# A change to a kernel

A Trainium2 kernel in raw Bass. Each change is traced through the code before it is run; then its result is given, and at the end why.

## The inputs

From the reference program:

~~~python
kernel_name = 'mk_flamingo_gated_d2_seqx_r8_daa9d4'
~~~

The reference program's inputs, by name, type and shape:

~~~text
x: float32 [16, 64, 256]
ctx_2048: float32 [16, 64, 256]
g_xattn: float32 [2]
g_ffn: float32 [2]
L0_xattn_ln_w: float32 [256]
L0_xattn_ln_b: float32 [256]
L0_xattn_wq: float32 [2048, 256]
L0_xattn_wq_scale: float32 []
L0_xattn_q_in_scale: float32 [256]
L0_xattn_wqx: float32 [2048, 256]
L0_xattn_wqx_scale: float32 []
L0_xattn_qx_in_scale: float32 [256]
L0_xattn_wk: float32 [1024, 256]
L0_xattn_wk_scale: float32 []
L0_xattn_k_in_scale: float32 [256]
L0_xattn_wv: float32 [1024, 256]
L0_xattn_wv_scale: float32 []
L0_xattn_v_in_scale: float32 [256]
L0_xattn_w_kv_x: float32 [2048, 256]
L0_xattn_qln_w: float32 [128]
L0_xattn_qln_b: float32 [128]
L0_xattn_kln_w: float32 [128]
L0_xattn_kln_b: float32 [128]
L0_xattn_qxln_w: float32 [128]
L0_xattn_qxln_b: float32 [128]
L0_xattn_kxln_w: float32 [128]
L0_xattn_kxln_b: float32 [128]
L0_xattn_wproj: float32 [256, 4096]
L0_xattn_proj_w_scale: float32 []
L0_xattn_proj_in_scale: float32 []
L0_xattn_proj_smooth: float32 [4096]
L0_ffn_router_w: float32 [32, 256]
L0_ffn_w_gate: float32 [32, 256, 96]
L0_ffn_w_up: float32 [32, 256, 96]
L0_ffn_w_down: float32 [32, 96, 256]
L1_xattn_gamma: float32 []
L1_ffn_gate_W_packed: int32 [2048, 128]
L1_ffn_gate_scales: float32 [2048, 8]
L1_ffn_up_W_packed: int32 [2048, 128]
L1_ffn_up_scales: float32 [2048, 8]
L1_ffn_down_W_packed: int32 [256, 1024]
L1_ffn_down_scales: float32 [256, 64]
~~~

## The kernel

This version passes the check below. Parts that the changes do not touch are left out, as marked.

~~~python
from contextlib import ExitStack
import numpy as np
import concourse.bass as bass
from concourse import mybir
ALU = mybir.AluOpType
ACT = mybir.ActivationFunctionType
AX = mybir.AxisListType
F32 = mybir.dt.float32
F32R = mybir.dt.float32r
BF16 = mybir.dt.bfloat16
U16 = mybir.dt.uint16
FP8 = mybir.dt.float8e4
I32 = mybir.dt.int32
P = 128
BATCH, SEQ, HID = 16, 64, 256
TOKENS = BATCH * SEQ
# ... lines 17 to 30 left out
def keep_busy(nc, k, bank, count):
    for _ in range(count):
        nc.tensor.matmul(k.ps[:, bank, :].rearrange("p (r n) -> p r n", r=4), k.ident[:],
                         k.ident[:].unsqueeze(1).broadcast_to([P, 4, P]), start=True, stop=True)
# ... lines 35 to 63 left out
def gated_attention(nc, k, a):
    x, ident, vec, ps = k.x, k.ident, k.vec, k.ps
    with ExitStack() as st:
# ... lines 67 to 91 left out
        qT = sb("qT", [P, 2, BATCH, HPG, SEQ], F32)
# ... lines 93 to 116 left out
        PROJ, S_BANK, PT_BANK, CAT_BANK = 0, 4, 5, 6
# ... lines 118 to 131 left out
        def _(sp):
# ... lines 133 to 151 left out
        def _(pe):
            mm = nc.tensor.matmul
            def project(h, i):
# ... lines 155 to 164 left out
                for bank, col, width, kind, wcol in ((0, 0, 256, 0, 0), (0, 256, 256, 1, 256), (1, 0, 128, 2, 512),
# ... lines 166 to 171 left out
                    for j, (c, left, w) in enumerate(steps):
                        last = mm(ps[:, first + bank, col:col + width], left[:, c, tokens], w[:, c, wcol:wcol + width],
                                  start=(j == 0), stop=(j == len(steps) - 1))
                last.then_inc(s["proj_ready"], 1)
            def turn_tile(h, i):
                n, bank = 4 * h + i, PROJ + 2 * (i % 2)
                pe.wait_ge(s["normed"], n + 1)
                for j in range(4):
                    last = nc.tensor.transpose(ps[:, bank, j * P:j * P + P], qn[:, i % 2, j, :], ident[:])
                last.then_inc(s["tq_ready"], 1)
                for j in range(2):
                    last = nc.tensor.transpose(ps[:, bank + 1, j * P:j * P + P], qn[:, i % 2, 4 + j, :], ident[:])
                last.then_inc(s["tk_ready"], 1)
            def scores(u, r):
# ... lines 186 to 192 left out
                for b in range(8):
                    batch = 8 * (u % 2) + b
                    for head in range(HPG):
                        last = mm(ps[SEQ * head:SEQ * head + SEQ, S_BANK, b * SEQ:b * SEQ + SEQ], qT[:, r, batch, head, :],
# ... lines 197 to 206 left out
            def values(u, r):
# ... lines 208 to 212 left out
                elif u < LAST:
# ... lines 214 to 217 left out
                for pair in range(4):
                    for b in range(2):
                        rows = slice(64 * b, 64 * b + 64)
                        last = mm(ps[:, cat_bank(u, r) + b, pair * P:pair * P + P], v_rows[rows, u % 3, pair, col:col + HD],
# ... lines 222 to 224 left out
            def outputs(u):
                pe.wait_ge(s["catq_ready"], 2 * u + 2)
                pe.wait_ge(s["wp_lo_done"], u // 2 + 1)
                for j in range(2):
                    for q in range(2):
                        t = 2 * j + q
                        steps = [(f, w) for f in range(2 * HPG) for w in (wp_hi, wp_lo)]
                        for n, (f, w) in enumerate(steps):
                            last = mm(ps[:, out_bank(u) + j, q * HID:q * HID + HID],
# ... lines 234 to 236 left out
            def last_outputs(r):
# ... lines 238 to 242 left out
                for t in range(4):
                    steps = [(h, w) for h in range(HPG) for w in (wp_hi, wp_lo)]
                    for n, (h, w) in enumerate(steps):
                        last = mm(ps[:, LAST_BANKS[t], 0:HID], catq_of(LAST)[:, r, h, t * P:t * P + P], w[:, HPG * r + h, :],
# ... lines 247 to 302 left out
        def _(act):
# ... lines 304 to 315 left out
            def squares(h, i):
# ... lines 317 to 321 left out
                for j in range(6):
                    bank = PROJ + 2 * (i % 2) + j // 4
                    last = nc.scalar.activation(square[:, i % 2, j, :], ps[:, bank, (j % 4) * P:(j % 4) * P + P], ACT.Square,
# ... lines 325 to 443 left out
        def _(pool):
# ... lines 445 to 487 left out
        def _(dve):
# ... lines 489 to 525 left out
            def normalise(h, i):
                n, bank = 4 * h + i, PROJ + 2 * (i % 2)
# ... lines 528 to 530 left out
                nc.vector.tensor_tensor(qn[:, i % 2, 0:4, :], ps[:, bank, :].rearrange("p (h d) -> p h d", h=4),
                                        rstd[:, i % 2, 0:4].unsqueeze(2).broadcast_to([P, 4, HD]), ALU.mult)
                dve.wait_ge(s["v_copied"], n + 1)
                nc.vector.tensor_tensor(qn[:, i % 2, 4:6, :], ps[:, bank + 1, 0:256].rearrange("p (h d) -> p h d", h=2),
# ... lines 535 to 577 left out
            def add_to_rows(first, count):
                rows = x[:, first:first + count, :].rearrange("p t o -> p (t o)")
                nc.vector.scalar_tensor_tensor(rows, acc[:, first:first + count, :].rearrange("p t o -> p (t o)"), out_scale[:, 0:1],
# ... lines 581 to 623 left out
                if ahead and h % 2 == 1:
                    weights_low(g + 1, 0)
                if is_unit(h - 2):
                    quantise(h - 2, 1)
                if is_unit(h - 1):
                    shift(h - 1, 1)
                if here:
                    normalise(h, 2)
                if is_unit(h - 2):
                    add_outputs(h - 2, 0)
                if here:
                    normalise(h, 3)
                if is_unit(h - 2):
                    add_outputs(h - 2, 1)
                if here:
                    queries(h, 2)
                if ahead and h % 2 == 1:
                    weights_low(g + 1, 1)
                if ahead and h % 2 == 0:
                    sum_weights(g + 1, 1)
                    centre_weights(g + 1, 1)
                if h % 2 == 1 and h < LAST:
                    output_weights_low(g)
                if is_unit(h - 1) and h < LAST:
                    totals(h - 1, 1)
                if h == 0:
                    quantise_rows(3)
                if is_unit(h - 1) and h < LAST:
                    quantise(h - 1, 0)
            row_stats(nc, dve, x, stats, mv, s["stats_done"], 0, ready=lambda n: (s[f"x_in{n // 4}"], 16))
            dve.wait_ge(s["v_in"], 16)
            nc.vector.reciprocal(r_in[:], vec[:, V_IN:V_IN + 8]).then_inc(s["params_ready"], 1)
            nc.vector.reciprocal(r_smooth[:], vec[:, V_SMOOTH:V_SMOOTH + 2 * HEADS].rearrange("p (a h) -> p a h", a=2)
                                 ).then_inc(s["params_ready"], 1)
            for t in range(4):
                nc.vector.tensor_scalar(w_scale[:, CH * t:CH * t + CH], vec[:, V_IN + CH * t:V_IN + CH * t + CH],
                                        vec[:, S_WQ + t:S_WQ + t + 1], None, ALU.mult).then_inc(s["params_ready"], 1)
            row_scale(nc, dve, x, h_rows, mv, row_std, s["row_std_done"], 1, s["row_normed"])
            for c in range(CH):
                sum_weights(0, c)
                centre_weights(0, c)
            quantise_rows(0)
            for c in range(CH):
                weights_low(0, c)
            for c in range(CH):
                dve.wait_ge(s["c_high"], c + 1)
                nc.vector.tensor_tensor(ctx_lo[:, c, :], ctx_in[:, c, :], ctx_hi[:, c, :].bitcast(F32), ALU.subtract
                                        ).then_inc(s["c_low"], 1)
            quantise_rows(1)
            dve.wait_ge(s["acc_zeroed"], 1)
            for h in range(UNITS):
                step(h)
            tail()
class TurnedNorm:
    def __init__(self, nc, k, st, name, interleaved):
        sb = lambda n, shape, dt: st.enter_context(nc.sbuf_tensor(name + n, shape, dt))
        sem = lambda n: st.enter_context(nc.semaphore(name + n))
        self.nc, self.k, self.interleaved = nc, k, interleaved
        self.h = sb("h", [P, TILES, HID], F32)
        self.stats = sb("stats", [P, TILES, 6], F32)
        self.mv = sb("mv", [P, TILES, 2], F32)
        self.rstd = sb("rstd", [P, TILES], F32)
        self.stats_done, self.rstd_step, self.normed, self.turned, self.high, self.low = [
            sem(n) for n in ("stats_done", "rstd_step", "row_normed", "rows_turned", "h_high", "h_low")]
    def vector_stats(self, dve, halves=(0, 1)):
        row_stats(self.nc, dve, self.k.x, self.stats, self.mv, self.stats_done, 0, halves=halves)
    def gpsimd(self, pool, halves=(0, 1)):
        row_rstd(self.nc, pool, self.mv, self.rstd, self.k.half_neg, self.stats_done, 0, self.rstd_step, 0, halves)
    def vector_rows(self, dve, halves=(0, 1)):
        row_scale(self.nc, dve, self.k.x, self.h, self.mv, self.rstd, self.rstd_step, 0, self.normed, halves)
    def vector_low(self, dve):
        nc, k = self.nc, self.k
        for j in range(2 * CH):
            half, c = divmod(j, CH)
            cols = slice(half * 512, half * 512 + 512)
            dve.wait_ge(self.high, j + 1)
            nc.vector.tensor_tensor(k.hT_lo[:, c, cols], k.ps[:, j, :], k.hT_hi[:, c, cols].bitcast(F32), ALU.subtract
                                    ).then_inc(self.low, 1)
    def tensor(self, pe):
        nc, k = self.nc, self.k
# ... lines 704 to 710 stand in the diff
                src = rows.rearrange("p (j c) -> p c j", c=CH)[:, c, :] if self.interleaved else rows[:, c * P:c * P + P]
                last = nc.tensor.transpose(k.ps[:, j, t * P:t * P + P], src, k.ident[:])
            last.then_inc(self.turned, 1)
    def scalar(self, act):
        nc, k = self.nc, self.k
        for j in range(2 * CH):
            half, c = divmod(j, CH)
            act.wait_ge(self.turned, j + 1)
            nc.scalar.copy(k.hT_hi[:, c, half * 512:half * 512 + 512], k.ps[:, j, :]).then_inc(self.high, 1)
C_HEADS, C_DIM, C_PARTS = 8, 8, 4
C_ROWS = C_DIM * C_PARTS
C_GROUP = P // C_ROWS
class Context:
    def __init__(self, nc, k, a, st):
        sb = lambda n, shape, dt: st.enter_context(nc.sbuf_tensor("context_" + n, shape, dt))
        self.nc, self.k, self.a = nc, k, a
        self.rows = sb("rows", [P, TILES, HID], F32)
        self.split = sb("split", [P, BATCH, HID], F32R)
        self.turned = sb("turned", [P, CH, TOKENS], F32)
        self.spread_in = sb("spread_in", [P, 4, P], F32)
        self.minus_in = sb("minus_in", [P, 2, P], F32)
        self.spread = sb("spread", [P, 4, P], F32R)
        self.minus = sb("minus", [P, 2, P], F32R)
        self.mx = sb("mx", [P, CH, P], F32)
        self.vmask = sb("vmask", [P, 2, CH, C_HEADS, C_ROWS], F32)
        self.gain = sb("gain", [P, 1], F32)
        self.gain_ready = st.enter_context(nc.semaphore("context_gain_ready"))
        self.values_scaled = st.enter_context(nc.semaphore("context_values_scaled"))
        self.rows_in, self.spread_arrived, self.minus_arrived, self.turned_in, self.high, self.zeroed = [
            st.enter_context(nc.semaphore("context_" + n))
            for n in ("rows_in", "spread_arrived", "minus_arrived", "turned_in", "high", "zeroed")]
    def sync(self, sp):
        a = self.a
        sp.dma_start(self.rows[:], a["ctx"].rearrange("b s d -> (b s) d").rearrange("(n p) d -> p n d", p=P)).then_inc(self.rows_in, 16)
        sp.dma_start(self.spread_in[:], a["spread"]).then_inc(self.spread_arrived, 16)
        sp.dma_start(self.minus_in[:], a["minus"]).then_inc(self.minus_arrived, 16)
        sp.dma_start(self.turned[:], a["ctxT"]).then_inc(self.turned_in, 16)
    def scalar(self, act, par):
        act.wait_ge(self.rows_in, 16)
        split_high(self.nc.scalar.copy, self.split, self.rows, 0, TILES, self.high, (par,))
    def scalar_constants(self, act):
        act.wait_ge(self.spread_arrived, 16)
        self.nc.scalar.copy(self.spread[:], self.spread_in[:])
        act.wait_ge(self.minus_arrived, 16)
        self.nc.scalar.copy(self.minus[:], self.minus_in[:])
    def vector(self, dve, par):
        dve.wait_ge(self.high, par + 1)
        split_low(self.nc, self.split, self.rows, 0, TILES, None, (par,))
    def vector_gain(self, dve):
        k = self.k
        self.nc.vector.tensor_scalar(self.gain[:], k.vec[:, S_GAMMA:S_GAMMA + 1], k.gain[:, 1:2], None, ALU.mult).then_inc(self.gain_ready, 1)
    def scalar_values(self, act):
        act.wait_ge(self.turned_in, 16)
        act.wait_ge(self.gain_ready, 1)
        flat = self.turned[:].rearrange("p c t -> p (c t)")
        self.nc.scalar.activation(flat, flat, ACT.Copy, scale=self.gain[:, 0:1]).then_inc(self.values_scaled, 1)
    def gpsimd(self, pool):
        nc = self.nc
        nc.gpsimd.memset(self.vmask[:], 0.0).then_inc(self.zeroed, 1)
        nc.gpsimd.memset(self.mx[:], 0.0)
        pool.wait_ge(self.zeroed, 1)
        for par in range(2):
            for head in range(C_HEADS):
                col = 2 * C_DIM + head // 2 % 2
                nc.gpsimd.memset(self.vmask[:, par, :, head, col:col + 1], 1.0)
def split_high(copy, split, rows, first, last, done, pars=(0, 1)):
    for par in pars:
        dst = split[0:64].rearrange("p (n b) f -> p n b f", b=2)[:, first:last, par]
        copy(dst, rows[64 * par:64 * par + 64, first:last]).then_inc(done, 1)
def split_low(nc, split, rows, first, last, done, pars=(0, 1)):
    for par in pars:
        pairs = split[:].rearrange("p (n b) f -> p n b f", b=2)[:, first:last, par]
        low = nc.vector.tensor_tensor(pairs[64:128], rows[64 * par:64 * par + 64, first:last], pairs[0:64].bitcast(F32), ALU.subtract)
        if done is not None:
            low.then_inc(done, 1)
class Router:
    def __init__(self, nc, k, a, st):
        sb = lambda n, shape, dt: st.enter_context(nc.sbuf_tensor("route_" + n, shape, dt))
        self.nc, self.k, self.a = nc, k, a
        E = EXPERTS
# ... lines 791 to 870 left out
class FourBitWeights:
    WALL = 6 * 2 * P
    def __init__(self, nc, k, a, st):
# ... lines 874 to 876 left out
        self.w_hi = sb("w_hi", [P, 2, self.WALL], F32R)
# ... lines 878 to 880 left out
        self.spread = sb("spread", [P, 3, HID], U16)
# ... lines 882 to 884 left out
        self.s = {n: st.enter_context(nc.semaphore("ffn_" + n))
                  for n in ("w_in0", "w_in1", "unpack", "w_ready", "w_hi_done", "w_lo_done")}
# ... lines 887 to 892 left out
    def unpack(self, dve, j, b, step, free):
        nc, s, base = self.nc, self.s, 4 * (2 * j + b)
        if step == 0:
# ... lines 896 to 899 left out
            nc.vector.scalar_tensor_tensor(self.spread[:], c, 4, c, ALU.logical_shift_left, ALU.bitwise_or).then_inc(s["unpack"], 1)
        elif step == 1:
            dve.wait_ge(s["unpack"], base + 1)
            nc.vector.tensor_scalar(self.mag[:], self.spread[:], 2, 0x1C1C, ALU.logical_shift_left, ALU.bitwise_and).then_inc(s["unpack"], 1)
        elif step == 2:
            dve.wait_ge(s["unpack"], base + 1)
            nc.vector.tensor_scalar(self.sign[:], self.spread[:], 4, 0x8080, ALU.logical_shift_left, ALU.bitwise_and).then_inc(s["unpack"], 1)
        elif step == 3:
# ... lines 908 to 935 left out
    def scalar_ahead(self, act):
        act.wait_ge(self.s["w_ready"], 2)
        act.wait_ge(self.s["w_hi_done"], 1)
        self.nc.scalar.copy(self.w_hi[:, 1, :], self.w_all[:, 1, :]).then_inc(self.s["w_hi_done"], 1)
    def gpsimd_high(self, pool, pieces):
        if 0 in pieces:
            pool.wait_ge(self.s["w_ready"], 1)
        for n in pieces:
            cols = slice(n * LOW_PIECE, n * LOW_PIECE + LOW_PIECE)
            last = self.nc.gpsimd.tensor_copy(self.w_hi[:, 0, cols], self.w_all[:, 0, cols])
        if self.WALL // LOW_PIECE - 1 in pieces:
            last.then_inc(self.s["w_hi_done"], 1)
    def gpsimd_low(self, pool, pieces):
        pool.wait_ge(self.s["w_hi_done"], 1)
        for n in pieces:
            cols = slice(n * LOW_PIECE, n * LOW_PIECE + LOW_PIECE)
            last = self.nc.gpsimd.tensor_tensor(self.w_lo[:, 0, cols], self.w_all[:, 0, cols], self.w_hi[:, 0, cols].bitcast(F32),
                                                ALU.subtract)
        if self.WALL // LOW_PIECE - 1 in pieces:
            last.then_inc(self.s["w_lo_done"], 1)
    def gpsimd_ahead(self, pool):
        self.turn.gpsimd(pool, halves=(0,))
def gated_mlp(nc, k, a, name, moe, gain):
    NBLK = 3 if moe else 2
    STEPS = 8
    WG, WD = NBLK * P, NBLK * HID
    WALL = 2 * CH * WG + WD
    ps, x, ident = k.ps, k.x, k.ident
    func = ACT.Silu if moe else ACT.Gelu_apprx_tanh
    G_BANK, U_BANK, R_BANK, OUT = 0, 1, 2, 4
    with ExitStack() as st:
        sb = lambda n, shape, dt: st.enter_context(nc.sbuf_tensor(name + n, shape, dt))
        sem = lambda n: st.enter_context(nc.semaphore(name + n))
        if moe:
            w_all = sb("w_all", [P, 2, WALL], F32)
            w_hi = sb("w_hi", [P, 2, WALL], F32R)
            w_lo = sb("w_lo", [P, 2, WALL], F32R)
            pick = sb("pick", [3 * EXPERTS, 2, NBLK * P], BF16)
        else:
            w_all, w_hi, w_lo = k.ffn.w_all, k.ffn.w_hi, k.ffn.w_lo
        zero = sb("zero", [P, 512], BF16)
        act_g = sb("act_g", [P, 2, 512], F32)
        inner = sb("inner", [P, 2, 512], F32)
        in_hi = sb("in_hi", [P, 2, 512], F32R)
        in_lo = sb("in_lo", [P, 2, 512], F32R)
        outT = sb("outT", [P, CH, TOKENS], F32)
        turn = TurnedNorm(nc, k, st, name, interleaved=False) if moe else k.ffn.turn
        router = Router(nc, k, a, st) if moe else None
        s = {n: sem(n) for n in ("pick_in0", "pick_in1", "zeroed", "g_ready", "act_done", "u_ready",
                                 "gated", "r_ready", "inner_done", "in_hi_done", "in_lo_done", "d_done", "out_copied", "turned", "x_updated", "stored")}
        s.update({n: sem(n) for n in ("w_in0", "w_in1", "w_hi_done", "w_lo_done")} if moe else k.ffn.s)
        block = st.enter_context(nc.Block())
        used = "gated" if moe else "inner_done"
        @block.sync
        def _(sp):
            def load(j, b, free):
                if free:
                    sp.wait_ge(s["w_lo_done" if moe else "w_ready"], 2 * j + b - 1)
                if moe:
                    sp.dma_start(w_all[:, b, :], a["experts"][2 * j + b]).then_inc(s[f"w_in{b}"], 16)
                    if free:
                        sp.wait_ge(s["r_ready"], 2 * NBLK * (2 * j + b - 1))
                    sp.dma_start(pick[:, b, :], a["pick"][2 * j + b]).then_inc(s[f"pick_in{b}"], 16)
                else:
                    k.ffn.load(sp, j, b)
            if moe:
                router.sync(sp)
                load(0, 0, False)
                load(0, 1, False)
                k.context.sync(sp)
            with sp.Fori(1, STEPS // 2) as j:
                load(j, 0, True)
                load(j, 1, True)
            if not moe:
                out_rows = k.out.rearrange("b s d -> (b s) d").rearrange("(n p) d -> p n d", p=P)
                for q in range(TILES // 2):
                    sp.wait_ge(s["x_updated"], q + 1)
                    sp.dma_start(out_rows[:, 2 * q:2 * q + 2, :], x[:, 2 * q:2 * q + 2, :]).then_inc(s["stored"], 16)
                sp.wait_ge(s["stored"], 16 * (TILES // 2))
        @block.gpsimd
        def _(pool):
            nc.gpsimd.memset(zero[:], 0.0).then_inc(s["zeroed"], 1)
            def low(j, b, free):
                pool.wait_ge(s["w_hi_done"], 2 * j + b + 1)
                for piece in range(0, WALL, LOW_PIECE):
                    cols = slice(piece, piece + LOW_PIECE)
                    last = nc.gpsimd.tensor_tensor(w_lo[:, b, cols], w_all[:, b, cols], w_hi[:, b, cols].bitcast(F32), ALU.subtract)
                last.then_inc(s["w_lo_done"], 1)
            if moe:
                turn.gpsimd(pool)
                low(0, 0, False)
                low(0, 1, False)
                k.context.gpsimd(pool)
            else:
                turn.gpsimd(pool, halves=(1,))
                low(0, 1, False)
            with pool.Fori(1, STEPS // 2) as j:
                low(j, 0, True)
                low(j, 1, True)
# ... lines 1035 to 1041 stand in the diff
                mm(ps[:, OUT + o, :], zero[:, 0:P], zero[:], start=True, stop=False, skip_group_check=True)
            def half_block(j, b, blk, half, first=False):
                v = 2 * NBLK * (2 * j + b) + 2 * blk + half
                tokens = slice(half * 512, half * 512 + 512)
                if blk == 0 and half == 0:
                    pe.wait_ge(s["w_lo_done"], 2 * j + b + 1)
                for sem_free, sem_ready, bank, base in (("act_done", "g_ready", G_BANK, 0), (used, "u_ready", U_BANK, CH * WG)):
                    if not first:
                        pe.wait_ge(s[sem_free], v)
                    steps = [(c, w, h) for c in range(CH) for w, h in ((w_hi, k.hT_hi), (w_lo, k.hT_hi), (w_hi, k.hT_lo))]
                    for n, (c, w, h) in enumerate(steps):
                        col = base + c * WG + blk * P
                        last = mm(ps[:, bank, :], w[:, b, col:col + P], h[:, c, tokens], start=(n == 0), stop=(n == len(steps) - 1))
                    last.then_inc(s[sem_ready], 1)
                if moe:
                    if blk == 0 and half == 0:
                        pe.wait_ge(s[f"pick_in{b}"], 16 * (j + 1))
                    if first:
                        router.tensor_turn(pe)
                        pe.wait_ge(router.rw_copied, 1)
                    else:
                        pe.wait_ge(s["inner_done"], v)
                    mm(ps[:, R_BANK, :], pick[:, b, blk * P:blk * P + P], k.rwT[:, tokens], start=True, stop=True
                       ).then_inc(s["r_ready"], 1)
            def down(j, b, blk, half):
                v = 2 * NBLK * (2 * j + b) + 2 * blk + half
                pe.wait_ge(s["in_lo_done"], v + 1)
                for o in range(CH):
                    for w, h in ((w_hi, in_hi), (w_lo, in_hi), (w_hi, in_lo)):
                        col = 2 * CH * WG + blk * HID + o * P
                        last = mm(ps[:, OUT + 2 * o + half, :], w[:, b, col:col + P], h[:, half, :],
                                  start=False, stop=False, skip_group_check=True)
                last.then_inc(s["d_done"], 1)
            def steps(j, first):
                for b in range(2):
                    for blk in range(NBLK):
                        for half in range(2):
                            n = (b * NBLK + blk) * 2 + half
                            half_block(j, b, blk, half, first=first and n == 0)
                            if n > 0:
                                down(j, (n - 1) // (2 * NBLK), (n - 1) // 2 % NBLK, (n - 1) % 2)
                            elif not first:
                                down(j - 1, 1, NBLK - 1, 1)
            pe.wait_ge(turn.low, 2 * CH)
            if moe:
                router.tensor_logits(pe)
            steps(0, True)
            with pe.Fori(1, STEPS // 2) as j:
                steps(j, False)
            down(STEPS // 2 - 1, 1, NBLK - 1, 1)
            for j in range(2 * CH):
                half, o = divmod(j, CH)
                pe.wait_ge(s["out_copied"], j + 1)
                for t in range(4 * half, 4 * half + 4):
                    bank = t // 2
                    last = nc.tensor.transpose(ps[:, bank, (t % 2) * HID + o * P:(t % 2) * HID + o * P + P],
                                               outT[:, o, t * P:t * P + P], ident[:])
                    if o == CH - 1 and t % 2:
                        last.then_inc(s["turned"], 1)
        @block.scalar
        def _(act):
            def high(j, b, free):
                if moe:
                    act.wait_ge(s[f"w_in{b}"], 16 * (j + 1))
                else:
                    act.wait_ge(s["w_ready"], 2 * j + b + 1)
                if free:
                    act.wait_ge(s["d_done"], 2 * NBLK * (2 * j + b - 1))
                nc.scalar.copy(w_hi[:, b, :], w_all[:, b, :]).then_inc(s["w_hi_done"], 1)
            def unit(j, b, blk, half, first):
                v = 2 * NBLK * (2 * j + b) + 2 * blk + half
                act.wait_ge(s["g_ready"], v + 1)
                if not first:
                    act.wait_ge(s[used], v - 1)
                nc.scalar.activation(act_g[:, half, :], ps[:, G_BANK, :], func).then_inc(s["act_done"], 1)
            def inner_high(j, b, blk, half, first):
                v = 2 * NBLK * (2 * j + b) + 2 * blk + half
                act.wait_ge(s["inner_done"], v + 1)
                if not first:
                    act.wait_ge(s["d_done"], v - 1)
                nc.scalar.copy(in_hi[:, half, :], inner[:, half, :]).then_inc(s["in_hi_done"], 1)
            def steps(j, first):
                for b in range(2):
                    for blk in range(NBLK):
                        for half in range(2):
# ... lines 1127 to 1129 left out
                            elif not first:
                                inner_high(j - 1, 1, NBLK - 1, 1, False)
                            unit(j, b, blk, half, first and n < 2)
                            if moe and first and n == 0:
                                router.scalar_copy(act)
                            if n == 1 and (moe or not first):
                                high(j, 1, not first)
                            if moe and first and n in (2, 4):
                                k.context.scalar(act, n // 2 - 1)
                            if moe and first and n == 6:
                                k.context.scalar_constants(act)
                            if moe and first and n == 8:
# ... lines 1142 to 1144 left out
            if moe:
# ... lines 1146 to 1162 left out
        def _(dve):
            def unit(j, b, blk, half, first):
# ... lines 1165 to 1169 left out
                if moe:
# ... lines 1171 to 1179 left out
            def steps(j, first):
                for b in range(2):
                    for blk in range(NBLK):
                        for half in range(2):
                            n = (b * NBLK + blk) * 2 + half
                            unit(j, b, blk, half, first and n < 2)
                            if moe and first and n in (4, 8):
                                k.context.vector(dve, n // 4 - 1)
                            if not moe and not (isinstance(j, int) and j == STEPS // 2 - 1) and n % (2 * NBLK) > 0:
                                for step in range(2 * (n % (2 * NBLK)) - 2, 2 * (n % (2 * NBLK))):
                                    k.ffn.unpack(dve, j + 1, b, step, True)
            if moe:
# ... lines 1192 to 1197 left out
            else:
                k.ffn.vector_last_stats(dve)
# ... lines 1200 to 1210 left out
def mixture_of_experts(nc, k, a):
    k.context_stack = ExitStack()
    k.context = Context(nc, k, a, k.context_stack)
    with ExitStack() as st:
# ... lines 1215 to 1218 left out
        gated_mlp(nc, k, a, "moe_", moe=True, gain=2)
def nvfp4_mlp(nc, k, a):
    with ExitStack() as st:
# ... lines 1222 to 1224 left out
        gated_mlp(nc, k, a, "ffn_", moe=False, gain=3)
    k.late_stack.close()
    k.context_stack.close()
def channel_attention(nc, k, a):
    x, ident, vec, ps = k.x, k.ident, k.vec, k.ps
    k.late_stack = ExitStack()
    k.ffn = FourBitWeights(nc, k, a, k.late_stack)
    with ExitStack() as st:
# ... lines 1233 to 1238 left out
        split = sb("split", [P, BATCH, HID], F32R)
        c_split, cT = k.context.split, k.context.turned
        spread, minus, mx, vmask = k.context.spread, k.context.minus, k.context.mx, k.context.vmask
# ... lines 1242 to 1246 left out
        weighed = sb("weighed", [P, HID], F32)
        part = sb("part", [P, HID], F32)
        s = {n: sem(n) for n in ("stats_done", "rstd_step", "row_normed", "h_high", "rest_high", "h_low", "rest_low",
                                 "a_ready", "a_taken", "b_ready", "b_taken", "pv_done", "values_set",
                                 "out_taken", "inverted", "scaled", "turned_back", "weighed")}
        A_BANK, B_BANK, OUT_BANK = 0, 4, 7
        PAIRS = C_HEADS // 2
        FIRST_TILES = 2
        block = st.enter_context(nc.Block())
        def a_use(b, what):
            return (PAIRS + 1) * b + what
        TURN = PAIRS
        b_use = {}
        for b, group in ((0, 0), (0, 1), (1, 0), (1, 1)):
            b_use["rows", b, group] = len(b_use)
        for b in range(BATCH):
            for kind, what in (("rows", 0), ("head", 0), ("head", 1), ("head", 2), ("head", 3), ("head", 4), ("head", 5),
                               ("rows", 1), ("head", 6), ("head", 7)):
                if kind == "head":
                    b_use[kind, b, what] = len(b_use)
                elif b + 2 < BATCH:
                    b_use[kind, b + 2, what] = len(b_use)
        def cut(head):
            group, j = divmod(head, C_GROUP)
            return group, slice(C_ROWS * j, C_ROWS * j + C_ROWS)
        def scale_rows(engine, b, t):
            to, rows = slice(64 * (b % 2), 64 * (b % 2) + 64), slice(64 * t, 64 * t + 64)
            dst = weighed[to, :].rearrange("p (b r t d) -> p t b r d", r=2, t=2, d=C_DIM)[:, t]
            src = turned[rows, b % 2].rearrange("p (b h r d) -> p h b r d", h=2, r=2, d=C_DIM)[:, 0]
            return engine.tensor_tensor(dst, src, inv[rows, b % 2].unsqueeze(3).broadcast_to([64, HID // 32, 2, C_DIM]), ALU.mult)
        @block.sync
        def _(sp):
            k.ffn.load(sp, 0, 0)
            k.ffn.load(sp, 0, 1)
        @block.tensor
        def _(pe):
            mm = nc.tensor.matmul
            def replicate(b, group):
                n = b_use["rows", b, group]
                if n >= 3:
                    pe.wait_ge(s["b_taken"], n - 2)
                if 2 <= b < 2 * FIRST_TILES and group == 0:
                    pe.wait_ge(s["h_low"], b // 2 * 2 + 2)
                elif b >= 2 * FIRST_TILES and group == 0 and b % 4 == 0:
                    pe.wait_ge(s["rest_low"], b // 2)
                for which, src in enumerate((split, c_split)):
                    last = mm(ps[:, B_BANK + n % 3, which * HID:which * HID + HID], spread[:, 2 * group + which, :], src[:, b, :],
                              start=True, stop=True)
                last.then_inc(s["b_ready"], 1)
            def row_scores(b, pair):
                n = a_use(b, pair)
                if pair % 2 == 0:
                    pe.wait_ge(s["b_taken"], b_use["rows", b, pair // 2] + 1)
                if n >= 2:
                    pe.wait_ge(s["a_taken"], n - 1)
                for qt in range(CH):
                    for e in range(2):
                        group, rows = cut(2 * pair + e)
                        last = mm(ps[:, A_BANK + 2 * (n % 2) + e, qt * HID:qt * HID + HID], qk_rows[rows, b % 3, group, 0, qt * P:qt * P + P],
                                  qk_rows[rows, b % 3, group, 1, :], start=True, stop=True)
                last.then_inc(s["a_ready"], 1)
            def turn_maxima(b):
                n = a_use(b, TURN)
                pe.wait_ge(s["a_taken"], n)
                for qt in range(CH):
                    last = nc.tensor.transpose(ps[:, A_BANK + 2 * (n % 2), qt * P:qt * P + P], mx[:, qt, :], ident[:])
                last.then_inc(s["a_ready"], 1)
            def column_scores(b, pair):
                n = b_use["head", b, 2 * pair]
                if pair == 0:
                    pe.wait_ge(s["a_taken"], a_use(b, TURN) + 1)
                for e in range(2):
                    pe.wait_ge(s["b_taken"], n + e - 2)
                    group, rows = cut(2 * pair + e)
                    mm(ps[:, B_BANK + (n + e) % 3, :].rearrange("p (c n) -> p c n", c=CH), minus[rows, group, :],
                       mT[rows, b % 2, :].unsqueeze(1).broadcast_to([C_ROWS, CH, HID]), start=True, stop=False)
                for c in range(CH):
                    for e in range(2):
                        group, rows = cut(2 * pair + e)
                        last = mm(ps[:, B_BANK + (n + e) % 3, c * HID:c * HID + HID], qk_rows[rows, b % 3, group, 1, c * P:c * P + P],
# ... lines 1327 to 1335 stand in the diff
                    pe.wait_ge(s["values_set"], b + 1)
                    if b > 0:
                        pe.wait_ge(s["out_taken"], b)
                for c in range(CH):
                    for quarter in range(4):
                        t, e = divmod(quarter, 2)
                        last = mm(ps[32 * quarter:32 * quarter + 32, OUT_BANK, 0:HID], vmask[:, b % 2, c, 2 * turn + t + 4 * e, :],
                                  probs[:, 4 * turn + quarter, c * HID:c * HID + HID],
                                  start=(turn == 0 and c == 0), stop=(turn == 1 and c == CH - 1))
                last.then_inc(s["pv_done"], 1)
            keep_busy(nc, k, OUT_BANK, 8)
            pe.wait_ge(s["h_low"], 2)
            replicate(0, 0)
            replicate(0, 1)
            row_scores(0, 0)
            replicate(1, 0)
            row_scores(0, 1)
            replicate(1, 1)
            for pair in range(2, PAIRS):
                row_scores(0, pair)
                spare(5)
            turn_maxima(0)
            row_scores(1, 0)
            for b in range(BATCH):
                if b + 2 < BATCH:
                    replicate(b + 2, 0)
                if b + 1 < BATCH:
                    row_scores(b + 1, 1)
                column_scores(b, 0)
                if b > 0:
                    weigh(b - 1, 1)
                else:
                    spare(4)
                if b + 1 < BATCH:
# ... lines 1370 to 1378 stand in the diff
                if b + 2 < BATCH:
                    replicate(b + 2, 1)
                weigh(b, 0)
                if b == 0:
                    spare(6)
                column_scores(b, 3)
                if b + 1 < BATCH:
# ... lines 1386 to 1392 stand in the diff
                n = b_use["rows", b, group]
                act.wait_ge(s["b_ready"], n + 1)
                nc.scalar.copy(qk_rows[:, b % 3, group].rearrange("p w n -> p (w n)"), ps[:, B_BANK + n % 3, :]).then_inc(s["b_taken"], 1)
            def exponent(b, head):
                n = b_use["head", b, head]
                act.wait_ge(s["b_ready"], n + 1)
                if b > 0 and head % 4 == 0:
                    act.wait_ge(s["pv_done"], 2 * (b - 1) + head // 4 + 1)
                nc.scalar.activation(probs[:, head, :], ps[:, B_BANK + n % 3, :], ACT.Exp, scale=float(C_DIM) ** -0.5
                                     ).then_inc(s["b_taken"], 1)
            for t in range(FIRST_TILES):
                act.wait_ge(s["row_normed"], t + 1)
                split_high(nc.scalar.copy, split, h, t, t + 1, s["h_high"])
            for b in range(2):
                for group in range(2):
                    take_rows(b, group)
            for b in range(BATCH):
                if b + 2 < BATCH:
                    take_rows(b + 2, 0)
                for head in range(6):
                    exponent(b, head)
                if b + 2 < BATCH:
                    take_rows(b + 2, 1)
                for head in range(6, C_HEADS):
                    exponent(b, head)
            k.ffn.scalar_ahead(act)
        @block.gpsimd
        def _(pool):
            def values(b):
                if b >= 2:
                    pool.wait_ge(s["pv_done"], 2 * (b - 1))
                flat = vmask[:, b % 2].rearrange("p c h m -> p c (h m)")
                for head in range(C_HEADS):
                    col = head * C_ROWS + head // 2 % 2 * C_DIM
                    src = cT[:, :, 64 * b + head * C_DIM:64 * b + head * C_DIM + C_DIM]
                    last = nc.gpsimd.tensor_copy(flat[:, :, col:col + C_DIM], src)
                last.then_inc(s["values_set"], 1)
            def scale_values(b):
                pool.wait_ge(s["inverted"], b + 1)
                pool.wait_ge(s["values_set"], min(b + 3, BATCH))
                if b >= 2:
                    pool.wait_ge(s["turned_back"], b // 2)
                for t in range(2):
                    scale_rows(nc.gpsimd, b, t).then_inc(s["scaled"], 1)
                    pool.wait_ge(s["scaled"], 2 * b + t + 1)
            def add_values(i):
                pool.wait_ge(s["turned_back"], i + 1)
                nc.gpsimd.tensor_tensor(x[:, i, :], x[:, i, :], part[:], ALU.add).then_inc(s["weighed"], 1)
                pool.wait_ge(s["weighed"], i + 1)
            row_rstd(nc, pool, mv, rstd, k.half_neg, s["stats_done"], 0, s["rstd_step"], 0)
            pool.wait_ge(k.context.values_scaled, 1)
            values(0)
            values(1)
            pool.wait_ge(s["row_normed"], TILES)
            for par in range(2):
                pool.wait_ge(*((s["values_set"], 2) if par == 0 else (s["rest_high"], 1)))
                dst = split[0:64].rearrange("p (n b) f -> p n b f", b=2)[:, FIRST_TILES:TILES, par]
                nc.gpsimd.tensor_copy(dst, h[64 * par:64 * par + 64, FIRST_TILES:TILES]).then_inc(s["rest_high"], 1)
            pool.wait_ge(s["rest_high"], 2)
            for b in range(2, BATCH):
                values(b)
                if b > 2 and b % 2 == 0:
                    add_values(b // 2 - 2)
                scale_values(b - 2)
                if 9 <= b <= 10:
                    k.ffn.gpsimd_high(pool, range(2 * (b - 9), 2 * (b - 9) + 2))
                if 11 <= b <= 12:
                    k.ffn.gpsimd_low(pool, range(2 * (b - 11), 2 * (b - 11) + 2))
            add_values(TILES - 2)
            scale_values(BATCH - 2)
            k.ffn.gpsimd_ahead(pool)
        @block.vector
        def _(dve):
            def maxima(b, pair):
                n = a_use(b, pair)
                dve.wait_ge(s["a_ready"], n + 1)
                group, j = divmod(2 * pair, C_GROUP)
                dst = mx[:].rearrange("p q (j r) -> p j q r", j=C_GROUP)[:, j:j + 2, :, group]
                bank = A_BANK + 2 * (n % 2)
                nc.vector.tensor_reduce(dst, ps[:, bank:bank + 2, :].rearrange("p e (q l) -> p e q l", q=CH), AX.X, ALU.max
                                        ).then_inc(s["a_taken"], 1)
            def take_maxima(b):
                n = a_use(b, TURN)
                dve.wait_ge(s["a_ready"], n + 1)
                nc.vector.tensor_copy(mT[:, b % 2], ps[:, A_BANK + 2 * (n % 2), 0:HID]).then_inc(s["a_taken"], 1)
            def turn_values(b):
# ... lines 1479 to 1481 left out
                nc.vector.transpose(turned[:, b % 2], ps[:, OUT_BANK, 0:HID]).then_inc(s["out_taken"], 1)
# ... lines 1483 to 1507 left out
            for b in range(BATCH):
                if b + 1 < BATCH:
# ... lines 1510 to 1512 left out
                if b + 1 < BATCH:
                    maxima(b + 1, 2)
                if b == BATCH - 1:
                    k.ffn.vector_stats_ahead(dve, s["weighed"])
                if b > 0:
                    turn_values(b - 1)
                if b + 1 < BATCH:
# ... lines 1520 to 1525 left out
                elif b < 15:
                    k.ffn.unpack(dve, 0, (b - 3) // 6, (b - 3) % 6, False)
                if b + 1 < BATCH:
                    take_maxima(b + 1)
                if b + 2 < BATCH:
                    maxima(b + 2, 0)
            k.ffn.vector_ahead(dve, s["weighed"])
            turn_values(BATCH - 1)
            invert(BATCH - 1)
            last_scale(BATCH - 1)
# ... lines 1536 to 1548 left out
        k.ps = ctx.enter_context(nc.psum_tensor("ps", [P, 8, 512], F32))
# ... lines 1550 to 1563 left out
def lay_out(inputs):
# ... lines 1565 to 1574 left out
    spread = np.zeros((P, 2, 2, P), np.float32)
    for group in range(2):
        for which, low in enumerate((product % 2, product // 2)):
            source = 64 * low + (2 * group + head // 2 + C_GROUP * (head % 2)) * C_DIM + channel
            spread[source, group, which, row] = 1.0
    arrays["spread"] = spread.reshape(P, 4, P)
# ... lines 1581 to 1600 left out
def kernel(**inputs):
# ... lines 1602 to 1606 left out
    out = nc.dram_tensor("out_0", (BATCH, SEQ, HID), F32, kind="ExternalOutput").ap()
# ... lines 1608 to 1610 left out
~~~

## The check

Each version is built for the chip and then run in the instruction-level simulator with its race detector on. The run must end, and the outputs must be finite and agree with the reference within bounds. A version can fail by a data race, a semaphore race, a deadlock, NaN or inf, wrong values, a read of memory that it has not written, or a refusal by the build. The simulator fills memory that was never written with NaN and refuses most reads of bytes that still belong to an earlier tile.

## Change 1, to the kernel above

~~~diff
--- before.py
+++ after.py
@@ -704,7 +704,9 @@
         for j in range(2 * CH):
             half, c = divmod(j, CH)
             if self.interleaved and j == CH:
-                keep_busy(nc, k, 7, 2)
+                pe.wait_ge(k.ffn.s["w_hi_done"], 1)
+                for _ in range(7):
+                    nc.tensor.matmul(k.ps[:, 7, :], k.ffn.w_hi[:, 0, 0:P], k.ffn.w_hi[:, 0, 0:512], start=True, stop=True)
             pe.wait_ge(self.normed, 4 * half + 4)
             for t in range(4):
                 rows = self.h[:, half * 4 + t, :]
@@ -1035,7 +1037,8 @@
         @block.tensor
         def _(pe):
             mm = nc.tensor.matmul
-            keep_busy(nc, k, G_BANK, 5 if moe else 2)
+            if moe:
+                keep_busy(nc, k, G_BANK, 5)
             turn.tensor(pe)
             pe.wait_ge(s["zeroed"], 1)
             for o in range(2 * CH):
@@ -1327,9 +1330,9 @@
                                   qk_rows[rows, b % 3, group, 0, :], start=False, stop=(c == CH - 1))
                         if c == CH - 1:
                             last.then_inc(s["b_ready"], 1)
-            def spare(count):
+            def spare(count, bank=OUT_BANK):
                 for _ in range(count):
-                    mm(ps[:, OUT_BANK, HID:2 * HID], spread[:, 0, :], c_split[:, 0, :], start=False, stop=False, skip_group_check=True)
+                    mm(ps[:, bank, HID:2 * HID], spread[:, 0, :], c_split[:, 0, :], start=False, stop=False, skip_group_check=True)
             def weigh(b, turn):
                 pe.wait_ge(s["b_taken"], b_use["head", b, 4 * turn + 3] + 1)
                 if turn == 0:
@@ -1370,9 +1373,13 @@
                     row_scores(b + 1, 2)
                 if b == 0:
                     spare(4)
+                elif b == BATCH - 1:
+                    spare(4, A_BANK)
                 column_scores(b, 1)
                 if b == 0:
                     spare(4)
+                elif b == BATCH - 1:
+                    spare(4, A_BANK)
                 if b + 1 < BATCH:
                     row_scores(b + 1, 3)
                 column_scores(b, 2)
@@ -1386,7 +1393,9 @@
                     turn_maxima(b + 1)
                 if b + 2 < BATCH:
                     row_scores(b + 2, 0)
+            spare(8, A_BANK)
             weigh(BATCH - 1, 1)
+            spare(12, A_BANK)
         @block.scalar
         def _(act):
             def take_rows(b, group):
~~~

### Trace

1. The diff, hunk by hunk.
   - `TurnedNorm.tensor`, at `j == CH` when `interleaved`: two `keep_busy` calls into bank 7 become `pe.wait_ge(k.ffn.s["w_hi_done"], 1)` and seven F32R matmuls, reading `w_hi[:, 0, 0:P]` and `w_hi[:, 0, 0:512]` and writing `ps[:, 7, :]`.
   - `gated_mlp` tensor block: the `keep_busy` into `G_BANK` (bank 0) stays for moe and vanishes for the ffn.
   - `spare` gains `bank=OUT_BANK` and writes `ps[:, bank, HID:2 * HID]`.
   - At `b == BATCH - 1`, `spare(4, A_BANK)` comes twice, before and after `column_scores(b, 1)`.
   - After the loop, `spare(8, A_BANK)` and `spare(12, A_BANK)` surround `weigh(BATCH - 1, 1)`. `A_BANK` is 0.

2. Can the new wait on `w_hi_done` hang? `gated_mlp` builds the moe turn with `interleaved=False`, so the branch is skipped there, where `k.ffn` does not exist yet. For the ffn, `turn` is `k.ffn.turn`; its constructor line is left out. If it is not interleaved, the new code never runs. If it is, the increments are needed: `gpsimd_high` runs in `channel_attention` at b = 9 with pieces 0, 1 and at b = 10 with pieces 2, 3. The increment fires when `WALL // LOW_PIECE - 1` is in the pieces. `LOW_PIECE` is not printed; four pieces of `WALL` = 6*2*128 = 1536 give 384, so piece 3 raises the semaphore to 1. `scalar_ahead` then waits for 1 and raises it to 2. Both happen in the block before the ffn block. The semaphore keeps its value across blocks, because the ffn's `low(0, 1, False)` waits for 2 and only `scalar_ahead` gives that before any `high`. The wait is met on arrival.

3. Can different increments meet that wait? Value 1 can come only from Pool: Activation's first increment sits behind `act.wait_ge(self.s["w_hi_done"], 1)`. Later increments only raise it, and no clear appears. The order of increments is fixed.

4. Are the bytes read by the seven matmuls written, and left alone until read? Columns 0:512 of buffer 0 lie in pieces 0 and 1 and are covered before piece 3. Completion of only the last piece is signalled, but each Pool core works its own share in instruction order, and completion needs all eight cores, so the earlier pieces are in. The next writer of `w_hi[:, 0, :]` is Activation's `high(1, 0, True)`, which waits for `d_done >= 2 * NBLK * (2 * 1 + 0 - 1)` = 4. `d_done` is raised by `down`, which the tensor queue issues after `turn.tensor(pe)`, and the Trainium skill's TensorE page says that matmuls complete in program order. Middle and last trips (j = 2, 3) wait for 12 and 20, later still. The overwrite is therefore held behind the reads.

5. Are the operands legal? Stationary is [128, 128] F32R, moving [128, 512] F32R, output 512 fp32, exactly one 2 KiB bank. `half_block` already uses the same kind: `w_hi` slices as stationary and F32R `hT_hi` of 512 columns as moving. `w_hi` is allocated `[P, 2, self.WALL]`, so 512 is in bounds. Both operands start on partition 0. The producer is a `tensor_copy` into an F32R tensor, so the values are rounded.

6. Does bank 7 hold anything live at that point? The turn's own transposes use `ps[:, j, ...]` for j = 0..3. The accumulators at `OUT + o`, banks 4..7, are opened with `start=True` after `turn.tensor(pe)`, which overwrites the filler. Vector's last read of bank 7, `turn_values(BATCH - 1)`, belongs to the former block; the old code wrote bank 7 at this very place. The j = 0 iteration has waited for `self.normed` of 4, issued by Vector. Whether those first rows were normalised before `turn_values(15)` is in left-out lines, so the order rests on the end of the `nc.Block`, across which the kernel also reuses SBUF from its closed stacks without semaphores. The access set on bank 7 is unchanged in kind.

7. Does removing the ffn's opening `keep_busy` drop anything needed? It carried no wait and no increment, and left junk in bank 0. Bank 0's next writer is the transpose of j = 0, covering t = 0..3, all 512 columns. Nothing reads the junk.

8. Now `spare(…, A_BANK)` at b = 15: is bank 0 still being read by Vector? `a_use(15, pair)` is 75 to 78 and TURN is 79. The bank is `2 * (n % 2)` plus e: 75 takes 2 and 3, 76 takes 0 and 1, 77 takes 2 and 3, 78 takes 0 and 1, 79 takes 2. The last reader of bank 0 is `maxima(15, 3)`, which raises `a_taken` to 79. `turn_maxima(15)`, issued in trip b = 14, does `pe.wait_ge(s["a_taken"], n)` with n = 79. `column_scores(15, 0)` further waits for `a_use(15, TURN) + 1` = 80, so `take_maxima(15)` has also read bank 2. The first new spare is issued after that wait. No row scores or maxima for batch 16 exist, as `b + 1 < BATCH` and `b + 2 < BATCH` are false. Bank 0 is idle for both engines. Lines 1483 to 1507, with `invert` and `last_scale`, are left out; every printed Vector read of A banks is closed by the above.

9. Could accumulation flags cause harm? The spares use `start=False`, so they clear no bits. In bank 0 columns 256:512 hold the finite scores of n = 78, and adding 28 products of `spread` and `c_split` stays finite. Should the bits be clear, the write overwrites. Either result is unread: the ffn turn starts bank 0 afresh. As for `weigh(15, 0)` and `weigh(15, 1)`, which form an open group in bank 7 columns 0:256, the spares between them touch bank 0 only, and the zero region is per bank, so the group survives.

10. Row tiles: `column_scores` uses 32-row slices into banks 4..6, spares use all rows into bank 0. The preceding 32-row writes to bank 0 (n = 78) had completed, since Vector read them before `a_taken` 79. No two row tiles meet in one bank.

11. Are the spares' operands alive? `spread` and `c_split` belong to `k.context`, whose stack closes after `nvfp4_mlp`, and both were written in the moe block. The trailing `spare(12, A_BANK)` has no increment, but the next writer of bank 0 is the tensor queue itself, and these inputs are not reallocated in the ffn. `A_BANK` and `OUT_BANK` are assigned before `def spare`, so the default resolves. Trip b = 0 still passes `OUT_BANK`; trips 1 to 14 emit none.

12. Weighing: no fault was reached. The riskiest new access is the write into bank 0 beside Vector's maxima, closed by `pe.wait_ge(s["a_taken"], n)` with n = 79 in `turn_maxima(15)`; next is the read of `w_hi`, closed by `d_done` in `high`. The remaining doubt is in left-out lines. The forecast is that the version should pass.

Verdict before the run: it passes the check (chance of passing: 92 in 100).

### Result

The version passed the check.

## Why change 1 passed

A near version failed with a data race:

~~~text
PsumBankConflict: PSUM bank conflict (core 0): DVE READ(ps) and the earlier PE WRITE(ps) both use PSUM bank 7, partitions 0-31, and nothing orders them: the earlier instruction is PE instruction #5155 and engine DVE is only synchronized with PE instructions through #5143.
Prior Instruction I-9963 :  PE Matmult out=[dt.float32@ps_set+3840:[[4096, 128], [1, 256]]] in=[dt.float32r@context_split_set:[[4096, 128], [1, 256]], dt.float32r@context_spread_set:[[512, 128], [1, 128]]] start_tensor_calc=False stop_tensor_calc=False tile_size=(128, 128) tile_position=(0, 0) 
[cut]
~~~

From that version to this one:

~~~diff
--- before.py
+++ after.py
@@ -1331,7 +1331,7 @@
                         if c == CH - 1:
                             last.then_inc(s["b_ready"], 1)
-            def spare(count):
+            def spare(count, bank=OUT_BANK):
                 for _ in range(count):
-                    mm(ps[:, OUT_BANK, HID:2 * HID], spread[:, 0, :], c_split[:, 0, :], start=False, stop=False, skip_group_check=True)
+                    mm(ps[:, bank, HID:2 * HID], spread[:, 0, :], c_split[:, 0, :], start=False, stop=False, skip_group_check=True)
             def weigh(b, turn):
                 pe.wait_ge(s["b_taken"], b_use["head", b, 4 * turn + 3] + 1)
@@ -1374,11 +1374,11 @@
                 if b == 0:
                     spare(4)
-                elif b >= BATCH - 2:
-                    spare(3)
+                elif b == BATCH - 1:
+                    spare(4, A_BANK)
                 column_scores(b, 1)
                 if b == 0:
                     spare(4)
-                elif b >= BATCH - 2:
-                    spare(3)
+                elif b == BATCH - 1:
+                    spare(4, A_BANK)
                 if b + 1 < BATCH:
                     row_scores(b + 1, 3)
@@ -1394,7 +1394,7 @@
                 if b + 2 < BATCH:
                     row_scores(b + 2, 0)
-            spare(6)
+            spare(8, A_BANK)
             weigh(BATCH - 1, 1)
-            spare(12)
+            spare(12, A_BANK)
         @block.scalar
         def _(act):
~~~

The easiest place to break is a filler matmul beside a Vector access of the same PSUM bank. In the near version, `spare(3)` came before and after `column_scores(14, 1)` and wrote `ps[:, OUT_BANK, HID:2 * HID]`. That is element 7*512 + 256 = 3840, the offset in the message. Only the last `weigh` matmul increments `pv_done`, so `turn_values(13)`, which waits for that of `weigh(13, 1)`, is not told when these fillers finish. The message has Vector synchronised through #5143 and the write at #5155, exactly twelve later. That fits the last filler of the second `spare(3)` of trip b = 14 (three fillers, the six matmuls of `column_scores(14, 1)` and three fillers after `row_scores(15, 2)`) meeting `turn_values(13)`, which reads `ps[:, OUT_BANK, 0:HID]`. The pairing rests on the count, since the Vector instruction is not shown. The columns differ, but the message's rule counts bank and partitions, and the Trainium skill's PSUM page says the same of bank and quadrant.

The passing version drops the fillers of trip 14 and sends the later ones to bank 0. Batch 15 uses n = 75 to 79, and bank 0 is last read for n = 78, which raises `a_taken` to 79. `turn_maxima(15)` waits for 79. `column_scores(15, 0)` waits for `a_use(b, TURN) + 1` = 80 before the first new filler. No later row scores exist, so no printed Vector access of bank 0 remains in the block. The accumulation open in bank 7 is untouched.

The trace in hindsight. The forecast was right. Step 8 decided it: n = 78 is the last use of bank 0, and the waits for 79 and 80 precede every new filler. Its recount holds, as do the 28 fillers of step 9 and the `d_done` values 4, 12 and 20 of step 4. One detail of step 1 is false: the removed line `keep_busy(nc, k, 7, 2)` is one call that issues two matmuls, not two calls. Nothing in the forecast rests on it. The trace never said that leaving bank 7 was the point of the new argument. The piece size in step 2, the order across blocks in step 6 and the unseen Vector lines in step 8 rested on left-out lines. The pass shows that none of them hid a fault the simulator can see; no chip run is shown.

When filler matmuls that signal nothing are added or moved, check their bank against every other engine's accesses of that bank, whatever the columns: for those before the first filler find the wait or draining barrier (such as a Block end) that covers the last of them, and for those after the fillers find that engine's wait on the increment of a later matmul or of a later drain, direct or through another engine that had waited for it, or a draining barrier such as a Block end.
